# Building the window one-hot matrices on the vector engine: batched compare and dtype of the relative keys

A Trainium2 kernel in raw Bass, reviewed for correctness before it was run.

## The reference

~~~python
import numpy as np
import jax
import jax.numpy as jnp
def _softmax(x, axis=-1):
    return jax.nn.softmax(x, axis=axis)
def _gelu(x):
    return jax.nn.gelu(x, approximate=True)
def _silu(x):
    return jax.nn.silu(x)
def _sigmoid(x):
    return jax.nn.sigmoid(x)
def _layernorm(x, axis=-1, eps=1e-05):
    m = jnp.mean(x, axis=axis, keepdims=True)
    v = jnp.var(x, axis=axis, keepdims=True)
    return (x - m) / jnp.sqrt(v + eps)
def _scatter_add(tgt, idx, src, axis=0):
    return tgt.at[idx].add(src)
def _segment_sum(src, seg, n):
    return jax.ops.segment_sum(src, seg, n)
kernel_name = 'mk_gnn_preln_d2_gnn_r64_59b6d0'
def setup_inputs(seed: int=0):
    np.random.seed(seed)
    _w = jnp.asarray
    def _rec_inputs():
        import jax
        import jax.numpy as jnp
        _gk = jax.random.key(seed)
        x = -0.000202 + 1 * jax.random.normal(jax.random.fold_in(_gk, 1), (100000, 64), jnp.float32)
        src = jax.random.randint(jax.random.fold_in(_gk, 2), (50000,), 0, 100000, jnp.int32)
        dst = jax.random.randint(jax.random.fold_in(_gk, 3), (50000,), 0, 100000, jnp.int32)
        _o = jnp.argsort(dst, stable=True)
        src = src[_o]
        dst = dst[_o]
        edge_attr_32 = -5.16925e-05 + 1.00005 * jax.random.normal(jax.random.fold_in(_gk, 13), (50000, 32), jnp.float32)
        return (x, src, dst, edge_attr_32)
    x, src, dst, edge_attr_32 = _rec_inputs()
    def _L0_gnn_setup():
        import jax, jax.numpy as jnp
        import numpy as np
        N_NODES = 100000
        N_EDGES = 50000
        EDGE_OUT = 32
        HID = 128
        NODE_OUT = 64
        N_GRAPHS = 16
        key = jax.random.key(seed)
        ks = jax.random.split(key, 9)
        x = jax.random.normal(ks[0], (N_NODES, 64), dtype=jnp.float32)
        edge_index = jax.random.randint(ks[1], (2, N_EDGES), 0, N_NODES, dtype=jnp.int64)
        edge_attr = jax.random.normal(ks[2], (N_EDGES, EDGE_OUT), dtype=jnp.float32)
        u = jax.random.normal(ks[3], (N_GRAPHS, 1), dtype=jnp.float32)
        batch = jnp.sort(jax.random.randint(ks[4], (N_NODES,), 0, N_GRAPHS, dtype=jnp.int64))
        d_in = 3 * EDGE_OUT + 1
        W1 = jax.random.normal(ks[5], (d_in, HID), dtype=jnp.float32) / np.sqrt(d_in)
        b1 = jnp.zeros((HID,), dtype=jnp.float32)
        W2 = jax.random.normal(ks[6], (HID, NODE_OUT), dtype=jnp.float32) / np.sqrt(HID)
        b2 = jnp.zeros((NODE_OUT,), dtype=jnp.float32)
        return {'x': x, 'edge_index': edge_index, 'edge_attr': edge_attr, 'u': u, 'batch': batch, 'W1': W1, 'b1': b1, 'W2': W2, 'b2': b2}
    _L0_gnn_all = _L0_gnn_setup()
    _L0_gnn_in = {k: v for k, v in _L0_gnn_all.items() if k in ('u', 'W1', 'b1', 'W2', 'b2')}
    del _L0_gnn_all
    def _L1_gnn_setup():
        import jax, jax.numpy as jnp
        import numpy as np
        N_NODES = 100000
        key = jax.random.key(seed)
        k1, k2, k3, k4, k5 = jax.random.split(key, 5)
        feat = jax.random.normal(k1, (N_NODES, 64), dtype=jnp.float32)
        W = jax.random.normal(k2, (64, 64), dtype=jnp.float32) * 0.125
        b = jax.random.normal(k3, (64,), dtype=jnp.float32) * 0.01
        E = 25000
        src = jax.random.randint(k4, (E,), 0, N_NODES, dtype=jnp.int32)
        dst = jax.random.randint(k5, (E,), 0, N_NODES, dtype=jnp.int32)
        return {'feat': feat, 'W': W, 'b': b, 'src': src, 'dst': dst}
    _L1_gnn_all = _L1_gnn_setup()
    _L1_gnn_in = {k: v for k, v in _L1_gnn_all.items() if k in ('W', 'b')}
    del _L1_gnn_all
    return {'x': x, 'src': src, 'dst': dst, 'edge_attr_32': edge_attr_32, 'L0_gnn_u': _L0_gnn_in['u'], 'L0_gnn_W1': _L0_gnn_in['W1'], 'L0_gnn_b1': _L0_gnn_in['b1'], 'L0_gnn_W2': _L0_gnn_in['W2'], 'L0_gnn_b2': _L0_gnn_in['b2'], 'L1_gnn_W': _L1_gnn_in['W'], 'L1_gnn_b': _L1_gnn_in['b']}
def reference(x, src, dst, edge_attr_32, L0_gnn_u, L0_gnn_W1, L0_gnn_b1, L0_gnn_W2, L0_gnn_b2, L1_gnn_W, L1_gnn_b):
    import jax
    import jax.numpy as jnp
    def _L0_gnn_ref(x, edge_index, edge_attr, u, batch, W1, b1, W2, b2):
        import jax, jax.numpy as jnp
        import numpy as np
        N_NODES = 100000
        N_EDGES = 50000
        EDGE_OUT = 32
        HID = 128
        NODE_OUT = 64
        N_GRAPHS = 16
        N = x.shape[0]
        row = edge_index[0]
        seg_sum = jax.ops.segment_sum(edge_attr, row, num_segments=N)
        seg_max = jax.ops.segment_max(edge_attr, row, num_segments=N)
        cnt = jax.ops.segment_sum(jnp.ones((edge_attr.shape[0], 1), edge_attr.dtype), row, num_segments=N)
        seg_mean = seg_sum / jnp.maximum(cnt, 1.0)
        seg_max = jnp.where(cnt > 0, seg_max, 0.0)
        h = jnp.concatenate([seg_sum, seg_max, seg_mean, u[batch]], axis=1)
        h = jax.nn.relu(h @ W1 + b1)
        return h @ W2 + b2
    def _L1_gnn_ref(feat, W, b, src, dst):
        import jax, jax.numpy as jnp
        import numpy as np
        N_NODES = 100000
        agg = jax.ops.segment_sum(feat[src], dst, num_segments=feat.shape[0])
        h = agg @ W.T + b
        return jax.nn.relu(h)
    edge_index = jnp.stack([src, dst])
    batch0 = jnp.zeros((100000,), jnp.int32)
    h = jnp.maximum(_layernorm(x, axis=-1), 0.0)
    x = x + _L0_gnn_ref(h, edge_index, edge_attr_32, L0_gnn_u, batch0, L0_gnn_W1, L0_gnn_b1, L0_gnn_W2, L0_gnn_b2)
    h = jnp.maximum(_layernorm(x, axis=-1), 0.0)
    x = x + _L1_gnn_ref(h, L1_gnn_W, L1_gnn_b, src, dst)
    return x
_drawn_inputs = setup_inputs
def setup_inputs(seed=0):
    import zlib
    import numpy as np
    out = dict(_drawn_inputs(seed))
    spreads = {'L0_gnn_b1': (0.0, 0.1), 'L0_gnn_b2': (0.0, 0.1)}
    factors = {'L1_gnn_b': 8.0}
    for name, (base, spread) in spreads.items():
        noise = np.random.default_rng([zlib.crc32(name.encode()), seed]).standard_normal(out[name].shape)
        drawn = base * np.exp(spread * noise) if base else spread * noise
        out[name] = jnp.asarray(drawn.astype(out[name].dtype))
    for name, factor in factors.items():
        out[name] = (out[name] * factor).astype(out[name].dtype)
    return out
~~~

## The kernel before

This version passed the check below.

Parts that the change does not touch are left out, as marked.

~~~python
from contextlib import ExitStack
import concourse.bass as bass
from concourse import mybir
F32 = mybir.dt.float32
I32 = mybir.dt.int32
U32 = mybir.dt.uint32
BF16 = mybir.dt.bfloat16
F16 = mybir.dt.float16
ALU = mybir.AluOpType
ACT = mybir.ActivationFunctionType
AX = mybir.AxisListType
P = 128
N = 100000
E = 50000
FE = 32
D = 64
HID = 128
EPS = 1e-5
COLS = 512
POS = P * COLS
BT = 4
BLK = BT * P
BLOCKS = -(-E // BLK)
PAIRS = BLOCKS // 2
STEP = 1024
GROUP = 256
Q = STEP // GROUP
WP = 125
WROWS = 2 * WP
AHEAD = 2
REC = 98
KEY = 96
GROUPS = 400
SPAN = 7
PAD = GROUPS * GROUP
LAST = BLOCKS * Q
DUMMY = 2 * BLK
ROWS = N + DUMMY
SPARE = ROWS - BLOCKS * STEP
HALF_E = E // 2
LOW = 15
SPLIT = 507 * P
LOW_TOP = SPLIT + 255
HIGH_ADD = 2 ** 16 + 256 - SPLIT
BIG = 3.4028e38
XRING = 8
RRING = 3
WRING = 4
SRC_REC, SRC_WIN, SRC_HOT, SRC_EXP, SRC_ADD, SRC_PUT = 2, 5, 7, 8, 9, 10
DST_REC, DST_WIN, DST_HOT, DST_EXP, DST_ADD, DST_PUT = 3, 6, 8, 9, 10, 11
# ... lines 51 to 55 left out
def build(nc, x, src, dst, edge_attr, u, W1, b1, W2, b2, W, b, out):
    T = nc.dram_tensor("node_table", [ROWS, D], F32).ap()
    line = nc.dram_tensor("node_line", [2, POS + 2], F32).ap()
    rows_src = nc.dram_tensor("rows_src", [3, POS], F32).ap()
    rows_dst = nc.dram_tensor("rows_dst", [1, POS], F32).ap()
    recs = [nc.dram_tensor(f"records{s}", [(BLOCKS + 1) * BLK, REC], F32).ap() for s in range(2)]
    with ExitStack() as ctx:
        def sb(name, shape, dt=F32):
            return ctx.enter_context(nc.sbuf_tensor(name, shape, dt))
        def ps(name, shape):
            return ctx.enter_context(nc.psum_tensor(name, shape, F32))
        def sem(name):
            return ctx.enter_context(nc.semaphore(name))
        def several(name, k):
            return [sem(f"{name}_{b_}") for b_ in range(k)]
        def two(name):
            return several(name, 2)
        ident = sb("ident", [P, P])
        one = sb("one", [P, P])
        one_b = sb("one_b", [P, P], BF16)
        pos_i = sb("pos_i", [P, COLS], I32)
        pos_f = sb("pos_f", [P, COLS])
        low_i = sb("low_i", [P, COLS], I32)
        dummy_f = sb("dummy_f", [P, COLS])
        prow_i = sb("prow_i", [P, P], I32)
        bit_a = sb("bit_a", [P, P], I32)
        bit_b = sb("bit_b", [P, P], I32)
        flip = sb("flip", [P, 7, P])
        psign_i = sb("psign_i", [P, 1], I32)
        psign = sb("psign", [P, 1])
        eps_t = sb("eps_t", [P, 1])
        guard = sb("guard", [1, 2])
        node_i16 = sb("node_i16", [P, GROUP], I32)
        node_of = sb("node_of", [P, GROUP], F16)
        base_i = sb("base_i", [P, GROUPS], I32)
        base_f = sb("base_f", [P, GROUPS])
        span_f = sb("span_f", [P, SPAN])
        limit_i = sb("limit_i", [P, GROUPS], I32)
        limit = sb("limit", [P, GROUPS])
        pad_rec = sb("pad_rec", [P, SPARE // 96 * D])
        w1_s = sb("w1_s", [96, HID])
        w1u = sb("w1u", [P, 1])
        b1_s = sb("b1_s", [P, 1])
        u_s = sb("u_s", [P, 1])
        w2_s = sb("w2_s", [P, D])
        b2_bc = sb("b2_bc", [P, D])
        w_s = sb("w_s", [D, 2 * D])
        b_bc = sb("b_bc", [P, D])
        wb_s = sb("wb_s", [D + 1, D])
        wd = sb("wd", [P, 2, D])
        bias_z = sb("bias_z", [P, 1])
        r0 = sb("r0", [P, P])
        c_neg = sb("c_neg", [P, D])
        c3 = [sb(f"c3_{s}", [P, D], BF16) for s in range(2)]
        nc3 = sb("nc3", [P, BT, D], BF16)
        part_b = [sb(f"part_b{q}", [P, D], BF16) for q in range(2)]
        part_f = [sb(f"part_f{q}", [P, D]) for q in range(3)]
        c_bc = sb("c_bc", [P, D])
        relub = sb("relub", [P, D])
        node_i = sb("node_i", [P, COLS], I32)
        srcs_i = sb("srcs_i", [P, COLS], I32)
        ka = sb("ka", [P, COLS])
        kb = sb("kb", [P, COLS])
        ha = sb("ha", [P, COLS])
        hb = sb("hb", [P, COLS])
        tm = sb("tm", [P, COLS])
        td = sb("td", [P, COLS])
        nodef = sb("nodef", [P, COLS])
        gidx_f = sb("gidx_f", [P, COLS])
        prev_f = sb("prev_f", [P, COLS])
        next_f = sb("next_f", [P, COLS])
        rowmax = sb("rowmax", [P, 1])
        pmax = sb("pmax", [1, P + 1])
        carry_p = sb("carry_p", [P, 1])
        dn_i = sb("dn_i", [P, COLS], I32)
        ds_i = sb("ds_i", [P, COLS], I32)
        dn_f = sb("dn_f", [P, COLS])
        ds_f = sb("ds_f", [P, COLS])
        pair = sb("pair", [P, 2], I32)
        gi = [sb(f"gi{s}", [P, COLS], I32) for s in range(2)]
        share = sb("share", [P, COLS])
        sx = sb("sx", [P, COLS], I32)
        rn = [sb(f"rn{s}", [P, COLS]) for s in range(2)]
        low_node_i = sb("low_node_i", [P, 2], I32)
        low_node = sb("low_node", [P, 1])
        bound = sb("bound", [P, SPAN])
        signs = sb("signs", [P, SPAN])
        less = sb("less", [P, SPAN + 1])
        in_group = sb("in_group", [P, SPAN])
        above = sb("above", [P, SPAN, GROUPS])
        sign_out = sb("sign_out", [P, COLS])
        over = sb("over", [1, GROUPS])
        over2 = sb("over2", [1, GROUPS])
        start_row = [sb(f"start_row{s}", [1, GROUPS], I32) for s in range(2)]
        start_f = sb("start_f", [1, GROUPS])
        wrong = sb("wrong", [P, 6])
        wrong1 = sb("wrong1", [P, 1])
        fast = sb("fast", [1, 1], I32)
        xa = [sb(f"xa{b_}", [P, BT, D]) for b_ in range(XRING)]
        source_i = sb("source_i", [P, BT], I32)
        stage_i = sb("stage_i", [P, BT], I32)
        c_rows = [sb(f"c_rows{b_}", [96, 2 * BLK]) for b_ in range(2)]
        feats = [sb(f"feats{b_}", [96, BLK]) for b_ in range(2)]
        carry = sb("carry", [96, 1])
        hid = [sb(f"hid{b_}", [P, BLK]) for b_ in range(2)]
        rec = [sb(f"rec{b_}", [P, BT, REC]) for b_ in range(RRING)]
        win = [sb(f"win{b_}", [P, Q, 2, REC]) for b_ in range(WRING)]
        rest = [sb(f"rest{b_}", [P, BT, D]) for b_ in range(2)]
        rel = [sb(f"rel{b_}", [P, Q, 2]) for b_ in range(2)]
        oneh = [[sb(f"oneh{s}_{b_}", [P, Q, 2, GROUP], BF16) for b_ in range(2)] for s in range(2)]
        din = [sb(f"din{b_}", [P, 2, BLK]) for b_ in range(2)]
        dout = [sb(f"dout{b_}", [P, 2, BLK]) for b_ in range(2)]
        stat = [sb(f"stat{b_}", [P, BT, 6]) for b_ in range(2)]
        mv = [sb(f"mv{b_}", [P, BT, 2]) for b_ in range(2)]
        sd = [sb(f"sd{b_}", [P, BT]) for b_ in range(2)]
        rstd = [sb(f"rstd{b_}", [P, BT]) for b_ in range(2)]
        nmr = [sb(f"nmr{b_}", [P, BT]) for b_ in range(2)]
        hn = [sb(f"hn{b_}", [P, BT, D]) for b_ in range(2)]
        agg = [sb(f"agg{b_}", [P, 2 * P]) for b_ in range(2)]
        whole = sb("whole", [P, BT, D])
        part = sb("part", [P, BT, D])
        gagg = sb("gagg", [D + 1, BLK])
        p_g = [ps(f"p_g{b_}", [P, BLK]) for b_ in range(2)]
        p_z = [ps(f"p_z{b_}", [P, BLK]) for b_ in range(2)]
        p_m = [ps(f"p_m{b_}", [P, BLK]) for b_ in range(2)]
        p_t = ps("p_t", [P, COLS])
        p_u = ps("p_u", [P, COLS])
        p_e = [p_t, p_u]
        p_s = [p_t, p_m[1]]
        s_w = sem("weights_loaded")
        s_const = sem("constants_made")
        s_pool = sem("pool_step")
        s_v = sem("vector_step")
        s_src = sem("src_loaded")
        s_pad = sem("pads_set")
        s_dpad = sem("dst_pads_set")
        s_dstl = sem("dst_loaded")
        s_dplane = sem("dst_planes")
        s_dturn = sem("dst_turned")
        s_dcols = sem("dst_columns")
        s_bound = sem("bounds_made")
        s_signs = sem("signs_summed")
        s_above = sem("above_made")
        s_base = sem("starts_summed")
        s_wrong = sem("wrong_counted")
        s_wsum = sem("wrong_summed")
        s_fast = sem("choice_made")
        table_ok = sem("table_ok")
        s_tail = sem("tail_filled")
        s_tt = two("to_turn")
        s_pt = two("pe_turned")
        s_pw = sem("pe_weights")
        s_line = sem("line_ready")
        s_lw = sem("line_written")
        s_nb = sem("neighbours_loaded")
        s_row = sem("rows_ready")
        s_rw = sem("rows_written")
        s_idx = sem("indices_ready")
        s_wts = sem("weights_ready")
        pool_blocks = sem("pool_blocks")
        pe_blocks = sem("pe_blocks")
        sp_steps = sem("sp_steps")
        s_r0 = sem("r0_ready")
        s_preset = sem("windows_preset")
        s_start = sem("src_starts_ready")
        gathered = several("gathered", XRING)
        rows_in = two("rows_in")
        scaled, turned, scanned, feats_ok = sem("scaled"), sem("turned"), sem("scanned"), sem("feats_ok")
        z_ok, hid_ok, m_ok = sem("z_ok"), sem("hid_ok"), sem("m_ok")
        upper_ok, rest_ok, middle_ok, lower_ok = sem("upper_ok"), sem("rest_ok"), sem("middle_ok"), sem("lower_ok")
        rec_out = several("rec_out", RRING)
        win_in = several("win_in", WRING)
        rel_ok, hot_ok, expanded, added = sem("rel_ok"), sem("hot_ok"), sem("expanded"), sem("added")
        d_in = [two(f"dense_in{s}") for s in range(2)]
        d_out = [two(f"dense_out{s}") for s in range(2)]
        stat_ok, var_ok, sd_ok, rstd_ok = sem("stat_ok"), sem("var_ok"), sem("sd_ok"), sem("rstd_ok")
        norm_ok, h_ok, ht_ok, hts_ok = sem("norm_ok"), sem("h_ok"), sem("ht_ok"), sem("hts_ok")
        g_dense_in, g_dense_ok, g_dense_out = two("g_dense_in"), two("g_dense_ok"), two("g_dense_out")
        g_row_in, g_row_ok, g_sent = two("g_row_in"), two("g_row_ok"), two("g_sent")
        g_pad, g_dst_in, g_rows_stored = sem("g_pad"), sem("g_dst_in"), sem("g_rows_stored")
        g_edge, g_source, g_x = sem("g_edge"), sem("g_source"), sem("g_x")
        g_stat, g_var, g_sd, g_rstd = sem("g_stat"), sem("g_var"), sem("g_sd"), sem("g_rstd")
        g_part = sem("g_part")
        g_norm, g_h, g_ht, g_c = sem("g_norm"), sem("g_h"), sem("g_ht"), sem("g_c")
        g_agg, g_carry, g_y, g_rec, g_stored = sem("g_agg"), sem("g_carry"), sem("g_y"), sem("g_rec"), sem("g_stored")
        turn_from, moves = [], 9 * 10 // 2
        for k in range(10, 17):
            turn_from.append(moves % 2)
            moves += 1 + (k - 9)
            turn_from.append(moves % 2)
            moves += 9
        key_tiles = [kb, ka]
        sorted_in, spare = key_tiles[moves % 2], key_tiles[1 - moves % 2]
        block = ctx.enter_context(nc.Block())
        def as_row(c):
            return c.rearrange("(a n) -> a n", a=1)
        def as_rows(c):
            return c.rearrange("(p j) -> p j", j=COLS)
        def words(tile):
            dims = "p t w" if len(tile.shape) == 3 else "p q a w"
            names = dims.replace("p ", "")
            flat = (tile[:, :, :] if len(tile.shape) == 3 else tile[:, :, :, :]).rearrange(f"{dims} -> p ({names})").bitcast(BF16)
            if len(tile.shape) == 3:
                return flat.rearrange("p (t w) -> p t w", w=2 * REC)
            return flat.rearrange("p (q a w) -> p q a w", a=2, w=2 * REC)
        def delta(k):
            return p_m[k % 2][:, 0:BT * D].rearrange("p (t d) -> p t d", d=D)
        high_half = [t[:, :, :].rearrange("p t d -> p (t d)").bitcast(BF16).rearrange("p (t d w) -> p t d w", t=BT, w=2)[:, :, :, 1] for t in rest]
        rec_words, win_words = [words(t) for t in rec], [words(t) for t in win]
        def rows_of(table, m, blocks=1):
            return table[STEP * m:STEP * (m + blocks), :].rearrange("(q p t) d -> p q (t d)", p=P, t=2)
        def looped_rows(table, m):
            return table[bass.ds(STEP * m, STEP), :].rearrange("(q p t) d -> p q (t d)", p=P, t=2)
        def buf_rows(tile, b_=0):
            return tile[:, b_, :].rearrange("p (q r) -> p q r", q=Q)
        def pair_rows(tile):
            return tile[:, :, :].rearrange("p b (q r) -> p (b q) r", q=Q)
        left = N - (BLOCKS - 1) * STEP - 2 * GROUP
        def rec_rows(side, n, width=REC):
            return recs[side][BLK * n:BLK * (n + 1), :].rearrange("(p t) r -> p (t r)", t=BT)
        @block.sync
        def _(sp):
# ... lines 278 to 326 left out
            def windows(side, m):
# ... lines 328 to 334 left out
                for q in range(Q):
                    sp.dma_start(win[g % WRING][0:WP, q, :, :],
                                 recs[side][bass.ds(at[q], WROWS), :].rearrange("(p a) r -> p a r", a=2)).then_inc(win_in[g % WRING], 16)
            def load_dense(side, k, table):
                if k >= 2 or side == 1:
                    sp.wait_ge(added, BLOCKS * side + max(2 * k - 2, 0))
                if side == 0 and k == PAIRS - 1:
                    sp.dma_start(buf_rows(din[k % 2], 0), rows_of(table, 2 * k)).then_inc(d_in[side][k % 2], 16)
                    sp.dma_start(buf_rows(din[k % 2], 1)[:, 0:2],
                                 x[N - left - 2 * GROUP:N - left, :].rearrange("(q p t) d -> p q (t d)", q=2, t=2)).then_inc(d_in[side][k % 2], 16)
                    sp.dma_start(buf_rows(din[k % 2], 1)[0:left // 2, 2], x[N - left:N, :].rearrange("(p t) d -> p (t d)", t=2)).then_inc(d_in[side][k % 2], 16)
                else:
# ... lines 347 to 379 left out
            with sp.Else():
                def dense(side, table, to):
                    def step(n):
                        if table is x and isinstance(n, int):
                            sp.dma_start(buf_rows(din[0])[:, 0:2],
                                         x[N - left - 2 * GROUP:N - left, :].rearrange("(q p t) d -> p q (t d)", q=2, t=2)).then_inc(g_dense_in[side], 16)
                            sp.dma_start(buf_rows(din[0])[0:left // 2, 2], x[N - left:N, :].rearrange("(p t) d -> p (t d)", t=2)).then_inc(g_dense_in[side], 16)
                        else:
# ... lines 388 to 428 left out
        def _(pool):
# ... lines 430 to 441 left out
            link(g.iota(node_i16[:, :], [[1, 2], [2, P]], base=0, channel_multiplier=0))
            link(g.iota(base_i[:, :], [[GROUP, GROUPS]], base=0, channel_multiplier=0))
            link(g.iota(limit_i[:, :], [[BLK, GROUPS // Q], [0, Q]], base=(AHEAD + 1) * BLK - WROWS, channel_multiplier=0))
            link(g.tensor_copy(node_of[:, :], node_i16[:, :]))
            link(g.tensor_copy(base_f[:, :], base_i[:, :]))
            link(g.tensor_copy(limit[:, :], limit_i[:, :]))
            link(g.tensor_scalar(span_f[:, :], prow_i[:, 0:SPAN], float(GROUP), GROUP - 0.5, ALU.mult, ALU.add))
            link(g.memset(guard[:, :], -1.0))
            link(g.memset(eps_t[:, :], EPS))
# ... lines 451 to 467 left out
            for s in range(2):
                for t in oneh[s]:
                    link(g.memset(t[96:P, :, :, :], 0.0))
                    link(g.memset(t[96:P, :, s, :], 1.0))
            pool.wait_ge(s_wts, 1)
            for r, (t, w) in enumerate(zip(win, win_words)):
                link(g.memset(t[96:P, :, :, :], 0.0))
                link(g.tensor_copy(w[96:P, :, 0, 0:D], c3[0][96:P, :].unsqueeze(1).to_broadcast([P - 96, Q, D])))
                g.tensor_copy(w[96:P, :, 1, 0:D], c3[1][96:P, :].unsqueeze(1).to_broadcast([P - 96, Q, D])).then_inc(s_preset, 1)
                pool.wait_ge(s_preset, r + 1)
            def gather_attr(n):
# ... lines 479 to 631 left out
        def _(dve):
# ... lines 633 to 657 left out
            link(v.scalar_tensor_tensor(bias_z[:, :], w1u[:, :], u_s[:, 0:1], b1_s[:, :], ALU.mult, ALU.add))
            v.tensor_scalar(r0[:, :], bias_z[:, :].to_broadcast([P, P]), 0.0, None, ALU.max).then_inc(s_r0, 1)
            v.tensor_scalar(relub[:, :], b_bc[:, :], 0.0, None, ALU.max)
            dve.wait_ge(s_pw, 1)
# ... lines 662 to 678 left out
            link(last)
            three_parts(c_bc, WP)
            link(v.tensor_copy(c3[0][:, :], part_f[1][:, :]))
            three_parts(b_bc, WP)
            link(v.tensor_copy(c3[1][:, :], part_f[1][:, :]))
            v.tensor_copy(rowmax[:, :], eps_t[:, :]).then_inc(s_wts, 1)
# ... lines 685 to 740 left out
            def sort(to_turn, turned_by, beside=lambda t: None):
# ... lines 742 to 783 left out
                for k in range(10, 17):
# ... lines 785 to 787 left out
                    link(v.tensor_tensor(keys[1][:, :].rearrange("c (b p) -> c b p", p=P),
                                         p_t[:, :].rearrange("c (b p) -> c b p", p=P),
                                         flip[:, k - 10:k - 9, :].to_broadcast([P, BT, P]), ALU.mult))
                    keys.reverse()
                    for q in range(k - 10, -1, -1):
# ... lines 793 to 796 left out
                    assert keys[0] is key_tiles[turn_from[2 * (k - 10) + 1]]
                    beside(2 * (k - 10) + 1)
                    dve.wait_ge(turned_by, 2 * (k - 10) + 2)
                    for q in range(8, -1, -1):
                        of = p_t if q == 8 else None
                        if k < 16:
                            exchange(pairs, 2 ** q, of=of, last=q == 0)
                        else:
                            exchange_halves(2 ** q, of=of, half_of=p_u if q == 8 else None)
                assert keys[0] is sorted_in and half[0] is ha
            def decode(ready):
                v.tensor_scalar(srcs_i[:, :], sorted_in[:, :].bitcast(I32), 2 ** LOW - 1, None, ALU.bitwise_and)
                link(v.tensor_scalar(node_i[:, :].bitcast(U32), sorted_in[:, :].bitcast(U32), LOW, None, ALU.logical_shift_right))
                v.tensor_scalar(tm[:, :], node_i[:, :], float(2 ** 16), None, ALU.is_ge)
                link(v.tensor_scalar(td[:, :], node_i[:, :], 2.0, -float(HIGH_ADD + LOW_TOP), ALU.mult, ALU.add))
                v.tensor_tensor(td[:, :], td[:, :], tm[:, :], ALU.mult)
                link(v.tensor_scalar(nodef[:, :], node_i[:, :], -1.0, float(LOW_TOP), ALU.mult, ALU.add))
                v.tensor_tensor(nodef[:, :], nodef[:, :], td[:, :], ALU.add).then_inc(s_line, 1)
                link(v.scalar_tensor_tensor(gidx_f[:, :], ha[:, :], float(HALF_E), srcs_i[:, :], ALU.mult, ALU.add))
                link(v.tensor_scalar(gidx_f[:, :], gidx_f[:, :], float(E - 1), None, ALU.min))
            turned_n = [14, 14]
            def to_columns(tile, turned_):
                return v.tensor_copy(tile[:, :].rearrange("c (n t) -> c t n", t=BT),
                                     turned_[:, :].rearrange("c (t n) -> c t n", n=P))
            def prepare(side, ka, kb):
                dve.wait_ge(s_nb, 32 * (side + 1))
                v.tensor_tensor(tm[:, :], nodef[:, :], prev_f[:, :], ALU.is_equal).then_inc(s_row, 1)
                dve.wait_ge(s_row, 1 + 3 * side)
                if side == 0:
                    link(v.tensor_scalar(td[:, :], tm[:, :], 2.0, -1.0, ALU.mult, ALU.add))
                    link(v.tensor_scalar(kb[:, :], tm[:, :], -1.0, 1.0, ALU.mult, ALU.add))
                    v.tensor_scalar(td[:, :], td[:, :], BIG, None, ALU.mult).then_inc(s_row, 1)
                    link(v.tensor_tensor(kb[:, :], kb[:, :], pos_f[:, :], ALU.mult))
                    v.reduce_max(rowmax[:, :], kb[:, :], AX.X).then_inc(s_tt[side], 1)
                    link(v.memset(pmax[:, 0:1], 0.0))
                    turned_n[side] += 1
                    dve.wait_ge(s_pt[side], turned_n[side])
                    link(v.tensor_copy(prev_f[0:1, 0:P], p_u[0:1, 0:P]))
                    v.tensor_tensor_scan(pmax[0:1, 1:P + 1], prev_f[0:1, 0:P], prev_f[0:1, 0:P], 0.0,
                                         ALU.max, ALU.max).then_inc(s_tt[side], 1)
                    turned_n[side] += 1
                    dve.wait_ge(s_pt[side], turned_n[side])
                    link(v.tensor_copy(carry_p[:, :], p_u[:, 256:257]))
                    link(v.tensor_tensor_scan(ka[:, :], kb[:, :], kb[:, :], carry_p[:, 0:1], ALU.max, ALU.max))
                    link(v.scalar_tensor_tensor(kb[:, :], ka[:, :], -1.0, pos_f[:, :], ALU.mult, ALU.add))
                    link(v.tensor_scalar(kb[:, :], kb[:, :], 1.0, None, ALU.add))
                    link(v.reciprocal(ha[:, :], kb[:, :]))
                    v.tensor_scalar(hb[:, :], ha[:, :], -1.0, 1.0, ALU.mult, ALU.add).then_inc(s_row, 1)
                    dve.wait_ge(s_row, 3)
                v.tensor_tensor(kb[:, :], nodef[:, :], next_f[:, :], ALU.not_equal)
                link(v.tensor_tensor(ka[:, :], nodef[:, :], dummy_f[:, :], ALU.subtract))
                v.tensor_tensor(ka[:, :], ka[:, :], kb[:, :], ALU.mult)
                link(v.scalar_tensor_tensor(kb[:, :], nodef[:, :], 1.0, kb[:, :], ALU.add, ALU.mult))
                v.tensor_scalar(kb[:, :], kb[:, :], -1.0, None, ALU.add)
                v.tensor_tensor(ka[:, :], ka[:, :], dummy_f[:, :], ALU.add).then_inc(s_tt[side], 1)
                turned_n[side] += 1
                dve.wait_ge(s_pt[side], turned_n[side])
                to_columns(gi[side], p_t)
                to_columns(sx, p_u).then_inc(s_tt[side], 1)
                turned_n[side] += 1
                dve.wait_ge(s_pt[side], turned_n[side])
                if side == 0:
                    to_columns(share, p_u)
                to_columns(rn[side], p_t).then_inc(s_idx, 1)
            dve.wait_ge(s_src, 64)
            encode()
            sort(s_tt[0], s_pt[0], beside_turn)
            decode(s_line)
            link(v.tensor_copy(low_node_i[:, 1:2], nodef[:, 0:1]))
            bounds(low_node_i[:, 1:2])
            prepare(0, sorted_in, spare)
            link(v.memset(carry[:, :], 0.0))
            def scans(n):
                dve.wait_ge(turned, n + 1)
                if n % 2 == 0:
                    dve.wait_ge(rows_in[n // 2 % 2], 48 * (n // 4 + 1))
                if n >= 1:
                    dve.wait_ge(feats_ok, n)
                if n >= 2:
                    dve.wait_ge(z_ok, n - 1)
                f, c, at = feats[n % 2], c_rows[n // 2 % 2], BLK * (n % 2)
                first = carry[:, 0:1] if n == 0 else feats[(n - 1) % 2][:, BLK - 1:BLK]
                v.tensor_tensor_scan(f[0:64, :], c[0:64, at:at + BLK], p_g[n % 2][0:64, :], first[0:64],
                                     ALU.mult, ALU.add)
                v.tensor_tensor_scan(f[64:96, :], c[64:96, at:at + BLK], p_g[n % 2][0:32, :], first[64:96],
                                     ALU.min, ALU.max).then_inc(feats_ok, 1)
            def remainder(k):
                dve.wait_ge(upper_ok, k + 1)
                if k >= 2:
                    dve.wait_ge(middle_ok, k - 1)
                v.tensor_tensor(rest[k % 2][:, :, :], delta(k), rec_words[k % RRING][:, :, 0:D], ALU.subtract).then_inc(rest_ok, 1)
            def lower(k):
                dve.wait_ge(rest_ok, k + 1)
                v.tensor_tensor(rec_words[k % RRING][:, :, 2 * D:3 * D], rest[k % 2][:, :, :], high_half[k % 2], ALU.subtract).then_inc(lower_ok, 1)
            def relative(side, m):
                k = BLOCKS * side + m
                dve.wait_ge(win_in[k % WRING], 16 * Q * (k // WRING + 1))
                v.tensor_tensor(rel[k % 2][0:WP, :, :], win[k % WRING][0:WP, :, :, KEY],
                                base_f[0:WP, Q * m:Q * (m + 1)].unsqueeze(2).to_broadcast([WP, Q, 2]),
                                ALU.subtract).then_inc(rel_ok, 1)
            def onehots(side, m):
                k = BLOCKS * side + m
                if m >= 2:
                    dve.wait_ge(expanded, k - 1)
                dve.wait_ge(rel_ok, k + 1)
                for q in range(Q):
                    for a in range(2):
                        last = v.tensor_scalar(oneh[side][m % 2][0:WP, q, a, :], node_of[0:WP, :],
                                               rel[k % 2][0:WP, q, a:a + 1], None, ALU.is_equal)
                last.then_inc(hot_ok, 1)
            def add_dense(side, m):
                k, pair_, b_ = BLOCKS * side + m, m // 2, m % 2
                dve.wait_ge(expanded, k + 1)
                if b_ == 0:
                    dve.wait_ge(d_in[side][pair_ % 2], 16 * (pair_ // 2 + 1) + (32 if side == 0 and pair_ == PAIRS - 1 else 0))
                    if pair_ >= 2:
                        dve.wait_ge(d_out[side][pair_ % 2], 16 * (pair_ // 2))
                if side == 0:
                    ins = v.tensor_tensor(dout[pair_ % 2][:, b_, :], p_e[k % 2][:, :], din[pair_ % 2][:, b_, :], ALU.add)
                else:
                    ins = v.scalar_tensor_tensor(dout[pair_ % 2][:, b_, :], p_e[k % 2][:, :], 0.0, din[pair_ % 2][:, b_, :], ALU.max, ALU.add)
                ins.then_inc(added, 1)
            for n in range(BLOCKS + SRC_ADD):
                if valid(n - SRC_ADD):
                    add_dense(0, n - SRC_ADD)
                if valid(n - SRC_HOT):
                    relative(0, n - SRC_HOT)
                if valid(n - SRC_REC):
                    remainder(n - SRC_REC)
                if valid(n):
                    scans(n)
                if valid(n - SRC_REC):
                    lower(n - SRC_REC)
                if valid(n - SRC_HOT):
                    onehots(0, n - SRC_HOT)
                if n == 1:
                    rows_above()
                if n == 2:
                    group_starts(0)
                    v.reduce_sum(wrong1[:, :], wrong[:, :], AX.X).then_inc(s_wrong, 1)
                if n == 4:
                    dve.wait_ge(s_wsum, 1)
                    v.tensor_scalar(fast[:, :], p_u[0:1, COLS - 1:COLS], 0.0, None, ALU.is_equal).then_inc(s_fast, 1)
            dve.wait_ge(table_ok, 1)
            dve.wait_ge(s_fast, 1)
            links = step[0]
            with dve.If(dve.value_load(fast[0:1, 0:1], min_val=0, max_val=1)):
                def moments(n):
                    k = BLOCKS + n
                    dve.wait_ge(gathered[k % XRING], 16 * BT * (k // XRING + 1))
                    for t in range(BT):
                        last = v.bn_stats(stat[n % 2][:, t, :], xa[k % XRING][:, t, :])
                    last.then_inc(stat_ok, 1)
                    dve.wait_ge(stat_ok, n + 1)
                    for t in range(BT):
                        last = v.bn_aggr(mv[n % 2][:, t, :], stat[n % 2][:, t, :])
                    last.then_inc(var_ok, 1)
                def norm(n):
                    dve.wait_ge(sd_ok, n + 1)
                    if n >= 2:
                        dve.wait_ge(h_ok, n - 1)
                    v.reciprocal(rstd[n % 2][:, :], sd[n % 2][:, :]).then_inc(rstd_ok, 1)
                    dve.wait_ge(rstd_ok, n + 1)
                    v.scalar_tensor_tensor(nmr[n % 2][:, :], mv[n % 2][:, :, 0], -1.0, rstd[n % 2][:, :],
                                           ALU.mult, ALU.mult).then_inc(norm_ok, 1)
                for n in range(BLOCKS + DST_ADD):
                    if valid(n - DST_ADD):
                        add_dense(1, n - DST_ADD)
                    if valid(n - DST_HOT):
                        relative(1, n - DST_HOT)
                    if valid(n - DST_REC):
                        remainder(BLOCKS + n - DST_REC)
                    if valid(n):
                        moments(n)
                    if valid(n - DST_REC):
                        lower(BLOCKS + n - DST_REC)
                    if valid(n - DST_HOT):
                        onehots(1, n - DST_HOT)
                    if valid(n):
                        norm(n)
            with dve.Else():
                step[0] = links
                def dense(side, row):
                    def step(n, parts=1):
                        dve.wait_ge(g_dense_in[side], 16 * (n + parts))
                        v.tensor_tensor(dout[0][:, 0, :].rearrange("p (q d) -> p q d", d=D),
                                        din[0][:, 0, :].rearrange("p (q d) -> p q d", d=D),
                                        row[:, :].unsqueeze(1).to_broadcast([P, 2 * BT, D]), ALU.add).then_inc(g_dense_ok[side], 1)
                        dve.wait_ge(g_dense_out[side], 16 * (n + 1))
                        v.tensor_copy(rowmax[:, :], eps_t[:, :])
                    with v.Fori(0, BLOCKS - 1) as n:
                        step(n)
                    step(BLOCKS - 1, parts=2 if side == 0 else 1)
                def stage_rows(side):
                    with v.Fori(0, BLOCKS) as n:
                        dve.wait_ge(g_row_in[side], 16 * (n + 1))
                        if side == 0:
                            v.tensor_tensor(part[:, :, :], rec_words[0][:, :, 0:D], rec_words[0][:, :, D:2 * D], ALU.add).then_inc(g_part, 1)
                            dve.wait_ge(g_part, n + 1)
                            v.tensor_tensor(whole[:, :, :], part[:, :, :], rec_words[0][:, :, 2 * D:3 * D], ALU.add)
                        else:
                            v.tensor_copy(whole[:, :, :], rec[0][:, :, 0:D])
                        v.tensor_copy(stage_i[:, :], sx[:, bass.ds(BT * n, BT)]).then_inc(g_row_ok[side], 1)
                        dve.wait_ge(g_sent[side], 16 * BT * (n + 1))
                        v.tensor_copy(rowmax[:, :], eps_t[:, :])
                dense(0, c_bc)
                stage_rows(0)
                v.memset(node_i[:, :], PAD).then_inc(g_pad, 1)
                for q in range(BT):
                    v.tensor_copy(ha[:, q * P:(q + 1) * P], bit_b[:, :])
                dve.wait_ge(g_dst_in, 64)
                encode()
                sort(s_tt[1], s_pt[1])
                decode(s_line)
                prepare(1, sorted_in, spare)
# ... lines 1012 to 1014 left out
                with v.Fori(0, BLOCKS) as n:
# ... lines 1016 to 1037 left out
                    v.scalar_tensor_tensor(whole[:, :, :], p_m[0][:, 0:BT * D].rearrange("p (t d) -> p t d", d=D), 0.0,
                                           relub[:, :].unsqueeze(1).to_broadcast([P, BT, D]),
                                           ALU.max, ALU.subtract).then_inc(g_rec, 1)
                    dve.wait_ge(g_stored, 16 * (n + 1))
# ... lines 1042 to 1046 left out
        def _(pe):
# ... lines 1048 to 1112 left out
            def expand(side, m):
                k = BLOCKS * side + m
                pe.wait_ge(hot_ok, k + 1)
                if k >= 2:
                    pe.wait_ge(added, k - 1)
                for q in range(Q):
                    for t in range(2):
                        to = p_e[k % 2][:, (2 * q + t) * D:(2 * q + t + 1) * D]
                        for a in range(2):
                            for w in range(3):
                                last = mm(to, oneh[side][m % 2][:, q, a, P * t:P * (t + 1)], win_words[k % WRING][:, q, a, D * w:D * (w + 1)],
                                          start=a == 0 and w == 0, stop=a == 1 and w == 2)
                last.then_inc(expanded, 1)
# ... lines 1126 to 1180 left out
_INS = ['x', 'src', 'dst', 'edge_attr_32', 'L0_gnn_u', 'L0_gnn_W1', 'L0_gnn_b1', 'L0_gnn_W2', 'L0_gnn_b2',
        'L1_gnn_W', 'L1_gnn_b']
def kernel(**inputs):
# ... lines 1184 to 1189 left out
    for name in _INS:
        a = _np.ascontiguousarray(inputs[name])
        arrays[f"in_{name}_dram"] = a
        args.append(nc.dram_tensor(f"in_{name}_dram", a.shape, _mybir.dt.from_np(a.dtype), kind="ExternalInput").ap())
    args.append(nc.dram_tensor("out_dram", (ROWS, D), _mybir.dt.float32, kind="ExternalOutput").ap())
# ... lines 1195 to 1198 left out
~~~

## The change

Each block needs eight 256-wide one-hot matrices, one per group `q` and record half `a`, to expand window records into node rows on the tensor engine. Eight `tensor_scalar` compares become one `tensor_tensor` compare. It broadcasts `node_of` over the eight slices and the relative key over the 256 node slots. `rel` is stored as F16 so both compare inputs share the 16-bit type of `node_of`, and the vector engine pays the per-instruction cost once instead of eight times.

~~~diff
--- before.py
+++ after.py
@@ -160,9 +160,9 @@
         hid = [sb(f"hid{b_}", [P, BLK]) for b_ in range(2)]
         rec = [sb(f"rec{b_}", [P, BT, REC]) for b_ in range(RRING)]
         win = [sb(f"win{b_}", [P, Q, 2, REC]) for b_ in range(WRING)]
         rest = [sb(f"rest{b_}", [P, BT, D]) for b_ in range(2)]
-        rel = [sb(f"rel{b_}", [P, Q, 2]) for b_ in range(2)]
+        rel = [sb(f"rel{b_}", [P, Q, 2], F16) for b_ in range(2)]
         oneh = [[sb(f"oneh{s}_{b_}", [P, Q, 2, GROUP], BF16) for b_ in range(2)] for s in range(2)]
         din = [sb(f"din{b_}", [P, 2, BLK]) for b_ in range(2)]
         dout = [sb(f"dout{b_}", [P, 2, BLK]) for b_ in range(2)]
         stat = [sb(f"stat{b_}", [P, BT, 6]) for b_ in range(2)]
@@ -898,13 +898,12 @@
                 k = BLOCKS * side + m
                 if m >= 2:
                     dve.wait_ge(expanded, k - 1)
                 dve.wait_ge(rel_ok, k + 1)
-                for q in range(Q):
-                    for a in range(2):
-                        last = v.tensor_scalar(oneh[side][m % 2][0:WP, q, a, :], node_of[0:WP, :],
-                                               rel[k % 2][0:WP, q, a:a + 1], None, ALU.is_equal)
-                last.then_inc(hot_ok, 1)
+                v.tensor_tensor(oneh[side][m % 2][0:WP, :, :, :].rearrange("p q a n -> p (q a) n"),
+                                node_of[0:WP, :].unsqueeze(1).to_broadcast([WP, 2 * Q, GROUP]),
+                                rel[k % 2][0:WP, :, :].rearrange("p q a -> p (q a)").unsqueeze(2).to_broadcast([WP, 2 * Q, GROUP]),
+                                ALU.is_equal).then_inc(hot_ok, 1)
             def add_dense(side, m):
                 k, pair_, b_ = BLOCKS * side + m, m // 2, m % 2
                 dve.wait_ge(expanded, k + 1)
                 if b_ == 0:
~~~

## The check

The check is the build for the chip, then a run in the instruction-level simulator with its race detector on. The run must end, and the outputs must be finite and agree with the reference within bounds. The ways it can end:

A. it passes
B. a data race: two accesses to the same memory (SBUF, PSUM or DRAM) that nothing orders, a PSUM bank conflict among them
C. a semaphore race: a wait that different increments can meet, or an increment or clear that is not ordered with a wait and can change what the wait sees
D. deadlock or hang: instructions wait on each other for ever, whether the build finds the cycle, the simulator stops, or the run times out
E. NaN or inf turns up in an output or on the way
F. wrong values: finite, but they differ from the reference by more than the check allows
G. a read of memory that was never written or still holds another tile's data, or an access out of bounds
H. the build refuses the kernel: no space, an operand or instruction that the hardware rules do not allow, or a check of the builder such as low-precision accumulation
I. the chip stops the program with an error

## The review, before the run

**Semaphores.** `onehots` still increments `hot_ok` exactly once per call, now on the only instruction. `expand` waits `hot_ok, k + 1`, so the counts match over both sides. `rel_ok`, `expanded` and `win_in` are unchanged.

**Read after write on `rel`.** `relative` increments `rel_ok`, and `onehots` waits `dve.wait_ge(rel_ok, k + 1)` before reading. Safe.

**Reuse of `rel`.** `rel[k % 2]` is rewritten by `relative` for k+2. In that same trip, `add_dense` for block k runs first and waits `expanded, k + 1`. The tensor engine raises that only after `hot_ok` reached k + 1, so the old compare has finished. `SRC_ADD - SRC_HOT` and `DST_ADD - DST_HOT` are both 2, so this holds on both sides.

**Reuse of `oneh`.** The tile written at m was last read by `expand` at m-2, and `expanded >= k - 1` covers it. Each side has its own pair of tiles. The write covers `0:WP`, the same bytes as the eight former writes, so ordering against the Pool presets of rows 96 and up does not change.

**Shapes and layout.** The output `p q a n -> p (q a) n` is contiguous, [125, 8, 256]. `node_of` gets a zero step on the middle dimension and `rel` a zero step on the last. Slice order (q, a) is the same in output and `rel`. Both inputs start at partition 0. The patterns have two free dimensions, and similar broadcasts already stand in `dense` and `relative`. No accumulation is involved, no PSUM is touched, and `rel` shrinks.

**Precision of the match.** `node_of` holds 0..255, exact in F16. Relative keys inside the group are exact. Integers up to 2048 are exact, and larger magnitudes cannot round into 0..255. The comparison therefore yields the same 0/1 values.

**Range of `rel`.** This place deserves the least trust. `relative` computes `KEY - base_f` and now stores the difference as F16, whose largest finite magnitude is 65504.

The keys come from `prepare`. `kb` is first `nodef != next_f`, then `(nodef + 1) * kb`, then minus 1. The last record of a node carries the node number and every other record carries -1. By its name and the turn order this becomes `rn`, which should be the source of the `KEY` column; the copy into the records is in omitted lines.

For a -1 record the difference is `-1 - 256*g`:
- At g = 255 it is -65281, which rounds to a finite -65280.
- At g = 256 (m = 64) it is -65537, past the rounding limit of 65520, so F16 gives -inf.
- At g = 391 it is -100097, also -inf.

Such records are common. 50000 random edges over 100000 nodes hit about 39350 distinct nodes, so about 10650 records are not the last of their node. Roughly a third of those lie above node 65536. Blocks 64 to 97 on the source side therefore certainly store -inf in `rel`.

Positive keys do no such harm. A window of 250 sorted records lies near its group, and a tail key of `PAD` gives at most a few thousand near the last groups.

The infinity is harmless arithmetically: `-inf == n` is 0, so the one-hot and output would be right. If only outputs were inspected, the kernel would pass. A check for finite values on intermediate writes stops at `relative(0, 64)`. The old F32 `rel` held these differences exactly. Clamping the difference before the narrow store, or keeping `rel` in F32, would remove the overflow.

Chances: A 0.32, B 0.02, C 0.01, D 0.01, E 0.58, F 0.03, G 0.01, H 0.02, I 0.00.

Forecast: E

## The result

The version produced NaN or inf.

~~~text
NonfiniteError: rel0 has 52736 nonfinite elements, 20.599999999999998%
~~~

## The repair

A later version passed the same check. Against the failing version:

~~~diff
--- before.py
+++ after.py
@@ -80,19 +80,19 @@
         prow_i = sb("prow_i", [P, P], I32)
         bit_a = sb("bit_a", [P, P], I32)
         bit_b = sb("bit_b", [P, P], I32)
         flip = sb("flip", [P, 7, P])
         psign_i = sb("psign_i", [P, 1], I32)
         psign = sb("psign", [P, 1])
         eps_t = sb("eps_t", [P, 1])
         guard = sb("guard", [1, 2])
         node_i16 = sb("node_i16", [P, GROUP], I32)
-        node_of = sb("node_of", [P, GROUP], F16)
+        node_of = sb("node_of", [P, GROUP], BF16)
         base_i = sb("base_i", [P, GROUPS], I32)
         base_f = sb("base_f", [P, GROUPS])
         span_f = sb("span_f", [P, SPAN])
         limit_i = sb("limit_i", [P, GROUPS], I32)
         limit = sb("limit", [P, GROUPS])
         pad_rec = sb("pad_rec", [P, SPARE // 96 * D])
         w1_s = sb("w1_s", [96, HID])
         w1u = sb("w1u", [P, 1])
         b1_s = sb("b1_s", [P, 1])
@@ -155,19 +155,19 @@
         source_i = sb("source_i", [P, BT], I32)
         stage_i = sb("stage_i", [P, BT], I32)
         c_rows = [sb(f"c_rows{b_}", [96, 2 * BLK]) for b_ in range(2)]
         feats = [sb(f"feats{b_}", [96, BLK]) for b_ in range(2)]
         carry = sb("carry", [96, 1])
         hid = [sb(f"hid{b_}", [P, BLK]) for b_ in range(2)]
         rec = [sb(f"rec{b_}", [P, BT, REC]) for b_ in range(RRING)]
         win = [sb(f"win{b_}", [P, Q, 2, REC]) for b_ in range(WRING)]
         rest = [sb(f"rest{b_}", [P, BT, D]) for b_ in range(2)]
-        rel = [sb(f"rel{b_}", [P, Q, 2], F16) for b_ in range(2)]
+        rel = [sb(f"rel{b_}", [P, Q, 2], BF16) for b_ in range(2)]
         oneh = [[sb(f"oneh{s}_{b_}", [P, Q, 2, GROUP], BF16) for b_ in range(2)] for s in range(2)]
         din = [sb(f"din{b_}", [P, 2, BLK]) for b_ in range(2)]
         dout = [sb(f"dout{b_}", [P, 2, BLK]) for b_ in range(2)]
         stat = [sb(f"stat{b_}", [P, BT, 6]) for b_ in range(2)]
         mv = [sb(f"mv{b_}", [P, BT, 2]) for b_ in range(2)]
         sd = [sb(f"sd{b_}", [P, BT]) for b_ in range(2)]
         rstd = [sb(f"rstd{b_}", [P, BT]) for b_ in range(2)]
         nmr = [sb(f"nmr{b_}", [P, BT]) for b_ in range(2)]
         hn = [sb(f"hn{b_}", [P, BT, D]) for b_ in range(2)]
~~~

## Which parts matter

Each of these was run through the same check:

- only the part of the repair at lines 89 to 89 (from `node_of = sb("node_of", [P, GROUP], F16)`) of the failing version: produced NaN or inf, as before
- only the part of the repair at lines 164 to 164 (from `rel = [sb(f"rel{b_}", [P, Q, 2], F16) for b_ in range(2)]`) of the failing version: passed the check

## Why

The fault is the dtype in the change: `rel = [sb(f"rel{b_}", [P, Q, 2], F16) for b_ in range(2)]`. `relative` stores a record's `KEY` minus `base_f` in it, and `base_f` is `256 * g` for group g.

In `prepare`, `kb` is first `nodef != next_f`, then `(nodef + 1) * kb`, then has 1 subtracted. The last record of a node gets the node number, and every earlier record of the same node gets -1. The copy into column `KEY` is in omitted lines, but the tool's count below fits it.

A -1 record stores `-1 - 256*g`. Block m handles groups 4m to 4m+3.
- At m = 63 the last group is 255. The value is -65281, which F16 rounds to a finite number.
- At m = 64 the groups are 256 to 259. The first value is -65537, beyond the F16 limit of 65504 and past its rounding limit of 65520. It becomes -inf.

On the source side k equals m, so block 64 uses `rel[0]`, which the message names as `rel0`.

The size in the message locates the check. 52736 is 20.6% of 256000, and 256000 = 125 × 8 × 256. That is the broadcast operand `to_broadcast([WP, 2 * Q, GROUP])` in `onehots`; the tile itself has only 1024 elements. So the checker objected when the compare read `rel`, not when `relative` wrote it.

Dividing by the 256 repeats leaves 206 infinite keys of 1000. About 50000 − 39350 = 10650 of 50000 records, 21.3%, should not be the last of their node, so the share fits as well. The message names no block. Block 64 is an inference from the arithmetic and the tile's name.

The line of the repair that counts is `rel = [sb(f"rel{b_}", [P, Q, 2], BF16) for b_ in range(2)]`. Run alone, it passed. BF16 has the exponent range of F32, so -65537 is stored as a finite number near -65536. It has eight significant bits, so integers up to 256 are exact. Keys 0 to 255 still match exactly, negative keys stay negative, and keys of 256 or more cannot round below 256.

This removes the infinity itself and does not merely silence the check.

The line for `node_of` does not matter to the result. Changed alone, it produced NaN or inf as before. Its values 0 to 255 are exact in both formats, and the passing part compared an F16 `node_of` with a BF16 `rel`.

The batched `tensor_tensor` compare stayed in the passing versions, so the batching is not what the check objected to.

Several points are not settled. Whether the old per-slice `tensor_scalar` with an F16 `rel` would have been stopped was not run. Whether the outputs of the failing version would have been right with the finiteness check off was not run. If the run stopped at source block 64, as inferred above, it did not reach the destination side.

## On a chip

Probably no harm: whether the store gives -inf or clamps to a large negative number, it equals none of 0 to 255, so the one-hot entry is 0 as it should be. This rests on the code; the skill pages say that the vector engine computes in FP32 but not what an F16 store does on overflow, and no chip run is shown.

## The review in hindsight

The forecast and the cause were right. The deciding step was to ask which keys lie far from their group, and to find that the -1 given to records that are not the last of their node yields "At g = 256 (m = 64) it is -65537". The review also judged correctly that comparing against -inf gives 0, and still did not let that decide for A.

One detail was wrong. It said "A check for finite values on intermediate writes stops at `relative(0, 64)`". The 256000 elements behind the percentage are the broadcast view read by the compare in `onehots`, so the stop came at the read. The review assumed where the checker looks, and no line of the code could have settled that.

## What to carry to other kernels

When a tile is narrowed to F16, bound every value stored in it, including sentinels that are meant only to fail a comparison. A marker such as -1 stops being small once a growing base is subtracted: here it passed the F16 range at group 256. An infinity that cannot change the result can still fail a finiteness check. If the values that must match are the integers 0 to 255, BF16 keeps them exact and has the exponent range of F32 as well; with it the kernel here passed. Check also that no other stored value rounds onto one that must match: in BF16 257 rounds to 256, which is harmless here because 256 is not compared against.
